# A change to a kernel

A Trainium2 kernel in raw Bass. Each change is traced through the code before it is run; then its result is given, and at the end why.

## The inputs

From the reference program:

~~~python
kernel_name = 'mk_gps_d2_gnn_r8_df8da5'
~~~

The reference program's inputs, by name, type and shape:

~~~text
x: float32 [1250, 512]
src: int32 [20000]
dst: int32 [20000]
L0_gnn_Wl0: float32 [512, 512]
L0_gnn_bl0: float32 [512]
L0_gnn_Wr0: float32 [512, 512]
L0_gnn_Wl1: float32 [512, 512]
L0_gnn_bl1: float32 [512]
L0_gnn_Wr1: float32 [512, 512]
L0_mix_w_qkv: float32 [1536, 512]
L0_mix_w_proj: float32 [512, 512]
L0_mix_b_proj: float32 [512]
L0_mix_w_q: float32 [8, 64]
L0_mix_w_k: float32 [8, 64]
L0_ffn_Wr: float32 [512, 8]
L0_ffn_br: float32 [8]
L0_ffn_W1: float32 [8, 512, 256]
L0_ffn_b1: float32 [8, 256]
L0_ffn_W2: float32 [8, 256, 512]
L0_ffn_b2: float32 [8, 512]
L1_gnn_t_emb: float32 [256]
L1_gnn_W: float32 [512, 512]
L1_gnn_b: float32 [512]
L1_gnn_Wt: float32 [256, 512]
L1_gnn_bt: float32 [512]
L1_mix_Wq: float32 [512, 512]
L1_mix_bq: float32 [512]
L1_mix_Wk: float32 [512, 512]
L1_mix_bk: float32 [512]
L1_mix_Wv: float32 [512, 512]
L1_mix_bv: float32 [512]
L1_mix_Wo: float32 [512, 512]
L1_mix_bo: float32 [512]
L1_mix_gamma: float32 [512]
L1_mix_beta: float32 [512]
L1_ffn_gate_w: float32 [64, 512]
L1_ffn_gate_b: float32 [64]
L1_ffn_w1: float32 [64, 512, 256]
L1_ffn_w3: float32 [64, 512, 256]
L1_ffn_w2: float32 [64, 256, 512]
~~~

## The kernel

This version passes the check below. Parts that the changes do not touch are left out, as marked.

~~~python
from contextlib import ExitStack
import concourse.bass as bass
from concourse import mybir
F32 = mybir.dt.float32
F16 = mybir.dt.float16
BF16 = mybir.dt.bfloat16
I32 = mybir.dt.int32
U32 = mybir.dt.uint32
ALU = mybir.AluOpType
ACT = mybir.ActivationFunctionType
AX = mybir.AxisListType
N, D, EDGES = 1250, 512, 20000
NP = 125
NT = N // NP
KD = D // 128
EC = 125
# ... lines 17 to 25 left out
CH = [(0, 500), (500, 500), (1000, 250)]
# ... lines 27 to 32 stand in the diff
E0, H0 = 8, 256
E1, H1N = 64, 256
GROUPS, GSIZE, TOPG = 8, 8, 4
CAP = 1024
ROUTE_SCALE = 2.5
BANKS = 8
SB = 128
WSETS = 4
# ... lines 41 to 46 left out
CREDIT = 2
class Products:
    def __init__(self):
        self.at, self.order, self.count = {}, [], {"act": 0, "dve": 0}
# ... lines 51 to 54 left out
    def add(self, key, consumer):
        self.count[consumer] += 1
        self.at[key] = (len(self.order), consumer, self.count[consumer])
        self.order.append(key)
        b = self.ring[self.turnof % len(self.ring)]
        self.turnof += 1
        self.banks[key], self.previous[key] = b, self.latest.get(b)
        self.latest[b] = key
    def bank(self, key):
        return self.banks[key]
    def done(self, key):
        return self.at[key][0] + 1
    def used(self, key):
        return self.at[key][1:]
# ... lines 69 to 74 left out
        self.xg, self.ahead, self.unroll, self.deep = xg, ahead, unroll, len(xg)
        self.experts, self.blocks, self.gated = experts, blocks, gated
        self.width = 2 * H1N if gated else H0
        self.parts = 6 if gated else 3
        self.wring, self.hot, self.routes, self.rank = wring, hot, routes, rank
        self.iota128, self.iota_s, self.rows, self.sums, self.b1, self.b2 = iota128, iota_s, rows, sums, b1, b2
        self.r0b, self.idxf, self.gates, self.expert_of, self.cum_i = r0b, idxf, gates, expert_of, cum_i
        self.nload, self.nblk, self.cuma, self.cumb, self.junk, self.bcols = nload, nblk, cuma, cumb, junk, bcols
        self.chosen, self.earlier = chosen, earlier
# ... lines 84 to 133 left out
def plan_products():
    pr = Products()
    def turn(ln):
        for t in range(NT):
            pr.add(("turn", ln, t), "act")
# ... lines 139 to 145 left out
    for key in (("wmix", 0), ("wmix", 1), ("top",), ("wmix", 2), ("spread",), ("wmix", 3)):
# ... lines 147 to 169 left out
    for p in range(KD):
        for c in range(NC):
# ... lines 172 to 186 stand in the diff
def gps_kernel(nc, x, src, dst, ident_d, same_d, head_d, before_d, iota_d, win_d, cols_d, wl0t, wr0t, wl1t, bl1, wr1t,
               wq, wqt, wk, wkt, wv, wprojt, bproj, wr, br, w1e, b1e, w2e, b2e, zeros_d,
               wg, bg, wt, bt, wq1, wk1, bk1, wv1, bv1, wo1, bo1, gamma, beta,
               gwt, gb, w1, w3, w2, xf0_d, y0_d, xf_d, out):
    pr = plan_products()
    with ExitStack() as ctx:
        def sb(name, shape, dt=F32):
            return ctx.enter_context(nc.sbuf_tensor(name, shape, dt))
        def sem(name):
            return ctx.enter_context(nc.semaphore(name))
        X = sb("X", [128, NT, D])
        XN = sb("XN", [128, NT, D])
        XNT = sb("XNT", [128, KD, N])
        AT = sb("AT", [128, NT * N])
        T1 = sb("T1", [128, KD * N])
        T2 = sb("T2", [128, NT * D])
        H1 = sb("H1", [128, NT * D])
        WW = sb("W", [128, 4 * KD * D])
        W = [WW[:, i * KD * D:(i + 1) * KD * D] for i in range(4)]
        SM = sb("SM", [128, 3 * D])
        ident = sb("ident", [128, 128])
        head8 = sb("head8", [128, KD, HEADS])
        cols = sb("cols", [128, 40])
        st = sb("st", [NP, NT, 6])
        mv = sb("mv", [NP, NT, 2])
        nv = sb("nv", [NP, 4, NT])
        small = sb("small", [128, 152])
        psum = [ctx.enter_context(nc.psum_tensor(f"ps{i}", [128, 512], F32)) for i in range(BANKS)]
# ... lines 215 to 228 left out
        w4 = [w.rearrange("p (k d) -> p k d", k=KD) for w in W]
# ... lines 230 to 245 left out
        key = xflat[0:EC, 4420:4744]
# ... lines 247 to 282 left out
        product_done = sem("product_done")
        act_used = sem("act_used")
        dve_used = sem("dve_used")
# ... lines 286 to 295 left out
        centre_ready, head_in = sem("centre_ready"), sem("head_in")
# ... lines 297 to 300 left out
        dstep = sem("dstep")
        var_ready, std_ready, xn_ready = sem("var_ready"), sem("std_ready"), sem("xn_ready")
        L = {}
# ... lines 304 to 319 left out
        rows_out, rows0_out = sem("rows_out"), sem("rows0_out")
# ... lines 321 to 333 stand in the diff
        iota8 = sb("iota8", [NP, 8])
        def pair_of(at, width):
# ... lines 336 to 363 left out
        m0 = Moe("m0", sem, E0, BLOCKS0, False, wring=WW[:, :].rearrange("p (s f) -> p s f", s=WSETS),
# ... lines 365 to 369 left out
                 chosen=T1[0:NP, 4810:4850].bitcast(BF16), earlier=T1[0:NP, 4850:4890].bitcast(BF16),
# ... lines 371 to 374 left out
        btmp = T2[0:NP, 1536:2048]
# ... lines 376 to 382 stand in the diff
        same = W[3][:, 1024:1152]
        bob = W[3][0:NP, 1152:1664]
        gammab, betab = SM[0:NP, 512:1024], SM[0:NP, 1024:1536]
        m1 = Moe("m1", sem, E1, BLOCKS1, True, wring=AT[:, 0:WSETS * 3072].rearrange("p (s f) -> p s f", s=WSETS),
# ... lines 387 to 389 left out
                 route_now=[W[3][0:NP, 840 + 32 * i:870 + 32 * i].bitcast(BF16) for i in range(2)],
# ... lines 391 to 405 stand in the diff
            sp.dma_start(rows_i[:, 0, :], src.rearrange("(r e) -> r e", r=ER)).then_inc(edges_in, 16)
            sp.dma_start(ident[:, :], ident_d).then_inc(const_in, 16)
            sp.dma_start(rowno, iota_d[0:ER, N:N + 2]).then_inc(const_in, 16)
# ... lines 409 to 442 left out
            def expert(m, e, s):
                if m.gated:
# ... lines 445 to 448 left out
                    last, at = w2, 2048
                else:
                    sp.dma_start(m.wring[:, s, 0:1024].rearrange("p (k m) -> p k m", k=KD),
                                 w1e[e].rearrange("a (k p) m -> p (a k) m", p=128)).then_inc(m.ew_in[s], 16)
# ... lines 453 to 462 stand in the diff
                sp.wait_ge(m.table_ready, 1)
                with sp.Fori(1, m.experts // WSETS) as g:
# ... lines 465 to 484 left out
            for r0_ in range(0, N, SB):
                rn = min(SB, N - r0_)
# ... lines 487 to 494 left out
            sp.dma_start(w4[1], wview(wo1)).then_inc(L["wo"], 16)
            sp.wait_ge(product_done, pr.done(("v", NT - 1)))
            sp.dma_start(w4[2], wview(wg)).then_inc(L["wg"], 16)
            sp.dma_start(same, same_d).then_inc(L["same"], 16)
            sp.dma_start(bob, brow(bo1)).then_inc(L["bo"], 16)
# ... lines 500 to 518 stand in the diff
            nc.gpsimd.partition_all_reduce(red, cand, ER, bass.bass_isa.ReduceOp.max).then_inc(lims_red, 1)
            for m in (m0, m1):
                for j, rows in enumerate((m.rows, m.sums[0])):
                    pool.dma_start(rows[N:N + SB, :], zeros_d).then_inc(m.scattered[j], 16)
# ... lines 523 to 527 left out
            def block_loop(m, rows_there):
# ... lines 529 to 580 left out
            for t in range(NT):
# ... lines 582 to 588 stand in the diff
                               ).then_inc(merged, 16)
# ... lines 590 to 598 left out
        def take(eng, key):
            eng.wait_ge(product_done, pr.done(key))
# ... lines 601 to 609 stand in the diff
                    nc.scalar.activation(XNT[:, :, t * NP:(t + 1) * NP],
                                         p[:, 0:KD * NP].rearrange("p (k n) -> p k n", k=KD), ACT.Copy
                                         ).then_inc(act_used, 1)
            def block_loop(m):
# ... lines 614 to 617 left out
                def silu(j, n):
                    act.wait_ge(m.h_done, n)
                    if m.gated:
                        act.wait_ge(m.h_made, n - 2)
                        nc.scalar.activation(sgb[j], psum[B_H[j]][:, 0:H1N], ACT.Silu).then_inc(m.silu_done, 1)
                    else:
                        act.wait_ge(m.h_turned, n - 2)
                        nc.scalar.activation(hrb[j], psum[B_H[j]][:, 0:H0], ACT.Relu).then_inc(m.h_made, 1)
                def move_h(j, n):
                    act.wait_ge(m.h_turned, n)
                    act.wait_ge(m.y_done, n - 2)
                    nc.scalar.activation(htb[j], psum[B_TH][:, 0:H1N], ACT.Copy).then_inc(m.h_moved, 1)
# ... lines 630 to 637 stand in the diff
                        move_h(b % 2, i * u + (b + 1 + CREDIT))
                        silu((b + 1) % 2, i * u + (b + 2 + CREDIT))
# ... lines 640 to 708 left out
            act.wait_ge(stage, S_Z)
# ... lines 710 to 712 left out
            for k in range(KD):
# ... lines 714 to 725 stand in the diff
            step = [0]
            def link(ins):
                step[0] += 1
                ins.then_inc(dstep, 1)
                dve.wait_ge(dstep, step[0])
            V = nc.vector
            def mark(ins):
                step[0] += 1
                ins.then_inc(dstep, 1)
                return step[0]
            summed = [0] * NT
            def stats(rows, t):
                stat_done[0] = mark(V.bn_stats(st[:, t, :], rows[:, t, :]))
            stat_done = [0]
# ... lines 740 to 745 left out
            def newton(v, r, t):
                link(V.tensor_tensor(t, r, r, ALU.mult))
                link(V.tensor_tensor(t, t, v, ALU.mult))
                link(V.tensor_scalar(t, t, -0.5, 1.5, ALU.mult, ALU.add))
                link(V.tensor_tensor(r, r, t, ALU.mult))
# ... lines 751 to 756 left out
            def finish_norm(count):
                dve.wait_ge(dstep, stat_done[0])
                for t in range(NT):
                    last = V.bn_aggr(mv[:, t, :], st[:, t, :])
                link(last)
                rsqrt_var(count)
            def normalize(rows, to):
# ... lines 764 to 787 stand in the diff
                    V.tensor_copy(then[:, 0:1 << i], now[:, 0:1 << i])
# ... lines 789 to 795 stand in the diff
                    link(V.scalar_tensor_tensor(out=m.junk, in0=now, scalar=b, in1=m.nblk, op0=ALU.is_le,
                                                op1=ALU.mult, accum_out=done))
                    link(V.tensor_tensor(first, b, done, ALU.subtract))
                    link(V.tensor_scalar(past, ex, float(m.experts), float(64 * SB), ALU.is_ge, ALU.mult))
                    link(V.scalar_tensor_tensor(out=first, in0=first, scalar=float(SB), in1=past, op0=ALU.mult,
                                                op1=ALU.add))
# ... lines 802 to 816 stand in the diff
                for counter in (m.onehot_made, m.index_ready, m.y_scaled) + ((m.h_made,) if m.gated else ()):
                    dve.sem_inc(counter, CREDIT)
                dve.sem_inc(m.table_ready, 1)
                def one_hot(j, n, b):
# ... lines 821 to 854 left out
                def scale_y(j, n, b, landed):
# ... lines 856 to 863 left out
                    else:
                        V.tensor_tensor(ysb[j], psum[B_Y[j]][:, :], m.b2[:, bass.ds(e * D, D)], ALU.add
# ... lines 866 to 872 stand in the diff
                    indices(b % deep, b + 1 + CREDIT, slice(b, b + 1))
                make_h(0, 1 + CREDIT)
# ... lines 875 to 1120 left out
            lg, l8, li, mask0 = r0[0], r0[1], r0[2], r0[3]
# ... lines 1122 to 1131 left out
            link(V.tensor_copy(l8, li.bitcast(U32)))
            V.tensor_tensor(mask0, iota8[:, :].rearrange("p (a e) -> p a e", a=1).to_broadcast([NP, NT, E0]),
# ... lines 1134 to 1146 stand in the diff
            block_loop(m0)
# ... lines 1148 to 1217 left out
            for k in range(KD):
                for c, (c0, cn) in enumerate(CH):
# ... lines 1220 to 1222 left out
                    if j >= 4:
                        dve.wait_ge(dve_used, pr.used(("attn", (j - 4) // NC, (j - 4) % NC))[1])
                    V.tensor_scalar(b, p[:, 0:cn], 1e-6, None, ALU.max).then_inc(dve_used, 1)
                    dve.wait_ge(dve_used, pr.used(("norm", k, c))[1])
# ... lines 1227 to 1322 stand in the diff
            mm = nc.tensor.matmul
            pe_big = [None] * NG
            def bank(key):
                before = pr.before(key)
                if before:
                    who, n = pr.used(before)
                    pe.wait_ge(used_sem[who], n)
                return psum[pr.bank(key)]
            def turn(ln, between=None):
                for t in range(NT):
                    if between:
                        between(t)
                    pe.wait_ge(xn_ready, NT * ln + t + 1)
                    p = bank(("turn", ln, t))
                    for k in range(KD):
                        last = nc.tensor.transpose(p[:, k * NP:(k + 1) * NP], XN[0:NP, t, k * 128:(k + 1) * 128],
                                                   ident[0:NP, 0:NP])
                    last.then_inc(product_done, 1)
# ... lines 1341 to 1344 left out
                def add(half, t, counts, start=False, stop=False):
                    return mm(p[:, 0:cn], half[0:NP, t, k * 128:(k + 1) * 128], counts[:, t, c0:c0 + cn],
                              start=start, stop=stop, skip_group_check=True)
# ... lines 1348 to 1404 left out
            def tile_product(key, terms, width=D, inc=True):
                p = bank(key)
                n = len(terms) * KD
                i = 0
                t = key[-1]
                for a, w in terms:
                    for k in range(KD):
                        last = mm(p[0:NP, 0:width], a[:, k, t * NP:(t + 1) * NP], w[:, k, :], start=(i == 0),
                                  stop=(i == n - 1))
                        i += 1
                last.then_inc(product_done, 1)
            def cols_product(key, terms, o, c0, cn):
# ... lines 1417 to 1424 left out
                last.then_inc(product_done, 1)
            def ranks(m, key, at, width):
                p = bank(key)[0:NP, 0:width]
                mm(p, before16, m.chosen[:, at:at + width], start=True, stop=False)
                mm(p, ones16.to_broadcast([NP, NP]), m.earlier[:, at:at + width], start=False, stop=True
                   ).then_inc(product_done, 1)
            def load_and_table(m, layer):
                p = bank(("load" + layer,))[:, 0:m.experts]
                mm(p, ones16.to_broadcast([NP, 128]), m.chosen[:, (NT - 1) * m.experts:], start=True, stop=False)
                mm(p, ones16.to_broadcast([NP, 128]), m.earlier[:, (NT - 1) * m.experts:], start=False, stop=True
                   ).then_inc(product_done, 1)
                pe.wait_ge(stage, S_TABLE0 if m is m0 else S_TABLE1)
                p = bank(("table" + layer,))
                for at, i in ((0, 2), (256, 0)):
                    for h, width in ((0, 128), (1, m.blocks - 128)):
# ... lines 1440 to 1445 left out
            def block_loop(m):
# ... lines 1447 to 1451 left out
                def expert(b):
                    return pe.value_load(m.expert_of[:, b], min_val=0, max_val=m.experts - 1)
# ... lines 1454 to 1495 left out
                u, deep, ahead = m.unroll, m.deep, m.ahead
# ... lines 1497 to 1504 stand in the diff
                    for first in range(0, u, 2):
                        find((first + ahead) % 2, i * u + (first + ahead + 1 + CREDIT))
# ... lines 1507 to 1531 left out
            def turn_tile(ln, t):
                pe.wait_ge(xn_ready, NT * ln + t + 1)
                p = bank(("turn", ln, t))
                for k in range(KD):
                    last = nc.tensor.transpose(p[:, k * NP:(k + 1) * NP], XN[0:NP, t, k * 128:(k + 1) * 128],
                                               ident[0:NP, 0:NP])
                last.then_inc(product_done, 1)
# ... lines 1539 to 1692 left out
            for k in range(KD):
                for c, (c0, cn) in enumerate(CH):
                    mm(bank(("norm", k, c))[:, 0:cn], ksb[:, k, :], qc[:, k, c0:c0 + cn], start=True, stop=True
                       ).then_inc(product_done, 1)
                    mm(bank(("attn", k, c))[:, 0:cn], kvb[:, k, :], qc[:, k, c0:c0 + cn], start=True, stop=True
                       ).then_inc(product_done, 1)
                    if k == c == 0:
                        pe.wait_ge(z_ready, NT)
                        pe.wait_ge(z_rest, NT)
# ... lines 1702 to 1732 stand in the diff
    import numpy as np
    import concourse.bacc as bacc
# ... lines 1735 to 1740 left out
    ident = np.eye(128, dtype=np.float32)
# ... lines 1742 to 1744 left out
    before = (np.arange(NP)[:, None] < np.arange(NP)[None, :]).astype(np.float32)
# ... lines 1746 to 1773 left out
    for name, a in named:
        arrays["in_" + name] = a
        args[name] = nc.dram_tensor("in_" + name, a.shape, mybir.dt.from_np(a.dtype), kind="ExternalInput").ap()
    args["xf0_d"] = nc.dram_tensor("layer_norm_rows_0", (N + SB, D), F32).ap()
    args["y0_d"] = nc.dram_tensor("expert_rows_0", (N + SB, D), F32).ap()
    args["xf_d"] = nc.dram_tensor("layer_norm_rows", (N + SB, D), F32).ap()
    args["out"] = nc.dram_tensor("out_0", (N + SB, D), F32, kind="ExternalOutput").ap()
# ... lines 1781 to 1783 left out
~~~

## The check

Each version is built for the chip and then run in the instruction-level simulator with its race detector on. The run must end, and the outputs must be finite and agree with the reference within bounds. A version can fail by a data race, a semaphore race, a deadlock, NaN or inf, wrong values, a read of memory that it has not written, or a refusal by the build. The simulator fills memory that was never written with NaN and refuses most reads of bytes that still belong to an earlier tile.

## Change 1, to the kernel above

~~~diff
--- before.py
+++ after.py
@@ -27,6 +27,8 @@
 NC = len(CH)
 CG = [(0, 350), (350, 350), (700, 350), (1050, 200)]
 NG = len(CG)
+TB = [(0, 6), (6, NT)]
+GATE_CH = [[(0, 500), (500, 250)], [(750, 500)]]
 HEADS, HD = 8, 64
 SCALE = HD ** -0.5
 EPS = 1e-5
@@ -172,15 +174,19 @@
             pr.add(("norm", p, c), "dve")
             pr.add(("attn", p, c), "dve")
             pr.add(("agg2", p, c), "act")
-    for t in range(NT):
-        pr.add(("out", t), "dve")
-    for t in range(NT):
-        pr.add(("gcn", t), "dve")
-    turn(3)
-    for g in range(2):
-        pr.add(("gate", g), "act")
-    for g in range(2):
-        pr.add(("pos", g), "dve")
+    for b, (t0, t1) in enumerate(TB):
+        for t in range(t0, t1):
+            pr.add(("out", t), "dve")
+        for t in range(t0, t1):
+            pr.add(("gcn", t), "dve")
+    for b, (t0, t1) in enumerate(TB):
+        for t in range(t0, t1):
+            pr.add(("turn", 3, t), "act")
+        for c in range(len(GATE_CH[b])):
+            pr.add(("gate", b, c), "act")
+        pr.add(("score", b), "act")
+    pr.add(("pos", 0), "dve")
+    pr.add(("pos", 1), "dve")
     pr.add(("load1",), "dve")
     pr.add(("table1",), "dve")
     return pr
@@ -321,13 +327,14 @@
         x_ready = sem("x_ready")
         z_ready, xb_ready, xg_ready = sem("z_ready"), sem("xb_ready"), sem("xg_ready")
         gcnb_ready = sem("gcnb_ready")
+        u_ready, ug_ready, gates_in, gates_split = sem("u_ready"), sem("ug_ready"), sem("gates_in"), sem("gates_split")
         exp_ready, map_ready = sem("exp_ready"), sem("map_ready")
         soft_in, soft_out = sem("soft_in"), sem("soft_out")
         q_in, q_ready = sem("q_in"), sem("q_ready")
         mask_ready = sem("mask_ready")
         routes_filled, norm0_ready = sem("routes_filled"), sem("norm0_ready")
         stage = sem("stage")
-        S_MASK0, S_TABLE0, S_Z, S_LAST, S_TABLE1 = 1, 2, 3, 4, 5
+        S_MASK0, S_TABLE0, S_Z, S_LAST, S_TABLE1 = 1, 2, 3, 4, 6
         routerw = SM[:, 1280:1312].rearrange("p (k e) -> p k e", k=KD)
         r0 = [H1[0:NP, i * 80:(i + 1) * 80].rearrange("p (t e) -> p t e", t=NT) for i in range(6)]
         brb = H1[0:NP, 480:488]
@@ -376,7 +383,7 @@
         kr, vr, qc = xraw, h1r, t1c
         z16, aggc = x16, H1[:, 0:KD * N].rearrange("p (k n) -> p k n", k=KD)
         otc = XNT
-        yr = AT[0:NP, 0:NT * D].rearrange("p (t d) -> p t d", t=NT)
+        yr = XN[0:NP]
         staged = [W[0][:, 512 * i:512 * (i + 1)] for i in range(4)]
         kvb = W[3][:, 0:512].rearrange("p (k m) -> p k m", k=KD)
         ksb = W[3][:, 512:1024].rearrange("p (k m) -> p k m", k=KD)
@@ -391,15 +398,19 @@
                  chosen=T2[0:NP, 1920:2240].bitcast(BF16), earlier=T2[0:NP, 2240:2560].bitcast(BF16),
                  xg=xg + [XN[:, i, :] for i in range(2)], ahead=AHEAD1, unroll=UNROLL1,
                  **tables((W[1], 512), E1, BLOCKS1), **small_of(W[3], 600, 4))
-        g1 = [H1[0:NP, i * 640:(i + 1) * 640] for i in range(8)]
+        g1 = ([H1[0:NP, i * 640:(i + 1) * 640] for i in range(3)]
+              + [H1[0:NP, 1920 + 80 * i:2000 + 80 * i] for i in range(4)])
+        gate_cols = H1[0:E1, 2560:2560 + N]
         g2 = [T2[0:NP, i * 640:(i + 1) * 640] for i in range(8)]
         gwv = W[0][:, 0:256].rearrange("p (k e) -> p k e", k=KD)
-        gbb = W[1][0:NP, 0:64]
+        gbb = W[0][0:NP, 256:320]
         def group_count(eng, m):
             eng.wait_ge(m.table_ready, 1)
             blocks = eng.value_load(m.cum_i[:, m.experts - 1:m.experts], min_val=m.experts,
                                     max_val=m.blocks - m.ahead - m.unroll)
             return eng.snap((blocks + (m.unroll - 1)) // m.unroll)
+        def sel_cols(t0, t1):
+            return g2[2].rearrange("p (t e) -> p e t", t=NT)[:, :, t0:t1]
         @block.sync
         def _(sp):
             sp.dma_start(rows_i[:, 1, :], dst.rearrange("(r e) -> r e", r=ER)).then_inc(edges_in, 16)
@@ -453,10 +464,11 @@
                     last, at = w2e, 1024
                 sp.dma_start(m.wring[:, s, at:at + 1024].rearrange("p (k o) -> p k o", k=2),
                              last[e].rearrange("a (k p) m -> p (a k) m", p=128)).then_inc(m.ew_in[s], 16)
-            def experts_loop(m):
+            def experts_loop(m, begun=False):
                 loads = 48 if m.gated else 32
                 for s_ in range(WSETS):
-                    expert(m, slice(s_, s_ + 1), s_)
+                    if not begun:
+                        expert(m, slice(s_, s_ + 1), s_)
                     if s_:
                         sp.wait_ge(m.ew_in[s_ - 1], loads)
                         sp.sem_inc(m.weights_arrived, 1)
@@ -500,19 +512,26 @@
             sp.wait_ge(dve_used, pr.used(("v", NT - 1))[1])
             sp.dma_start(gammab, brow(gamma)).then_inc(L["gamma"], 16)
             sp.dma_start(betab, brow(beta)).then_inc(L["beta"], 16)
-            sp.wait_ge(product_done, pr.done(("gcn", NT - 1)))
+            sp.wait_ge(dve_used, pr.used(("attn", KD - 1, NC - 1))[1])
             sp.dma_start(gwv, wview(gwt)).then_inc(L["gw"], 16)
             sp.dma_start(gbb, brow(gb)).then_inc(L["gb"], 16)
             sp.dma_start(before_m, before_d).then_inc(L["before"], 16)
             sp.dma_start(m1.iota_s, iota_d[0:NP, 0:SB]).then_inc(L["before"], 16)
-            for t in range(NT):
-                sp.wait_ge(x_ready, t + 1)
-                sp.dma_start(out[t * NP:(t + 1) * NP, :], X[0:NP, t, :]).then_inc(rows_out, 16)
-            for t in range(NT):
-                sp.wait_ge(xn_ready, 3 * NT + t + 1)
-                sp.dma_start(xf_d[t * NP:(t + 1) * NP, :], XN[0:NP, t, :]).then_inc(rows_out, 16)
-            experts_loop(m1)
-            sp.wait_ge(rows_out, 16 * 2 * NT)
+            sp.wait_ge(product_done, pr.done(("agg2", KD - 1, NC - 1)))
+            for s_ in range(WSETS):
+                expert(m1, slice(s_, s_ + 1), s_)
+            def store_rows(to, rows, t):
+                for r0_, rn in ((0, 112), (112, NP - 112)):
+                    sp.dma_start(to[t * NP + r0_:t * NP + r0_ + rn, :], rows[r0_:r0_ + rn, t, :]).then_inc(rows_out, 16)
+            for t0, t1 in TB:
+                for t in range(t0, t1):
+                    sp.wait_ge(x_ready, t + 1)
+                    store_rows(out, X, t)
+                for t in range(t0, t1):
+                    sp.wait_ge(xn_ready, 3 * NT + t + 1)
+                    store_rows(xf_d, XN, t)
+            experts_loop(m1, True)
+            sp.wait_ge(rows_out, 16 * 4 * NT)
         @block.gpsimd
         def _(pool):
             pool.wait_ge(lims_cand, 1)
@@ -582,7 +601,20 @@
                 nc.gpsimd.tensor_tensor(X[0:NP, t, :], X[0:NP, t, :], gcnb, ALU.add).then_inc(xg_ready, 1)
             pool.wait_ge(product_done, pr.done(("agg2", KD - 1, NC - 1)))
             fill_routes(m1)
-            block_loop(m1, (rows_out, 16 * 2 * NT))
+            for t in range(NT):
+                pool.wait_ge(u_ready, t + 1)
+                nc.gpsimd.tensor_tensor(XN[0:NP, t, :], XN[0:NP, t, :], gammab, ALU.mult).then_inc(ug_ready, 1)
+            for b, (t0, t1) in enumerate(TB):
+                pool.wait_ge(gates_in, b + 1)
+                gate = sel_cols(t0, t1)
+                parts = [m1.routes[:, :, t0:t1, i] for i in range(3, 6)]
+                for i in range(3):
+                    nc.gpsimd.tensor_copy(parts[i], gate).then_inc(gates_split, 1)
+                    if i < 2:
+                        pool.wait_ge(gates_split, 5 * b + 2 * i + 1)
+                        nc.gpsimd.tensor_tensor(gate, gate, parts[i], ALU.subtract).then_inc(gates_split, 1)
+                        pool.wait_ge(gates_split, 5 * b + 2 * i + 2)
+            block_loop(m1, (rows_out, 16 * 4 * NT))
             pool.sem_inc(m1.pool_passed, 1)
             for a, b in ((0, 640), (640, 1200), (1200, N)):
                 pool.dma_start(out[a:b, :], xf0_d[a:b, :], accum_op=ALU.add, max_dma_last_dim=4 * D
@@ -601,9 +633,12 @@
             return psum[pr.bank(key)]
         @block.scalar
         def _(act):
-            def roots(ln):
+            def roots(ln, t0=0, t1=NT):
                 act.wait_ge(var_ready, ln + 1)
-                nc.scalar.activation(nv[:, 1, :], nv[:, 0, :], ACT.Sqrt).then_inc(std_ready, 1)
+                nc.scalar.activation(nv[:, 1, t0:t1], nv[:, 0, t0:t1], ACT.Sqrt).then_inc(std_ready, 1)
+            def centre(to, rows, t, done):
+                nc.scalar.activation(to[0:NP, t, :], rows[0:NP, t, :], ACT.Identity, bias=nv[:, 3, t:t + 1],
+                                     scale=nv[:, 2, t:t + 1]).then_inc(done, 1)
             def turned(ln):
                 for t in range(NT):
                     p = take(act, ("turn", ln, t))
@@ -630,8 +665,8 @@
                 for counter in (m.x_moved, m.h_moved, m.silu_done if m.gated else m.h_made):
                     act.sem_inc(counter, CREDIT)
                 move_x(0, 1 + CREDIT)
+                silu(0, 1 + CREDIT)
                 move_x(1, 2 + CREDIT)
-                silu(0, 1 + CREDIT)
                 u = m.unroll
                 with act.Fori(0, group_count(act, m)) as i:
                     for b in range(u):
@@ -714,12 +749,31 @@
                 for c, (c0, cn) in enumerate(CH):
                     p = take(act, ("agg2", k, c))
                     nc.scalar.activation(aggc[:, k, c0:c0 + cn], p[:, 0:cn], ACT.Copy, scale=1 / XSCALE).then_inc(act_used, 1)
-            roots(4)
-            roots(5)
-            turned(3)
-            for g in range(2):
-                p = take(act, ("gate", g))
-                nc.scalar.activation(g1[0][:, 320 * g:320 * g + 320], p[0:NP, 0:320], ACT.Sigmoid).then_inc(act_used, 1)
+            def gates(b):
+                t0, t1 = TB[b]
+                for t in range(t0, t1):
+                    p = take(act, ("turn", 3, t))
+                    nc.scalar.activation(XNT[:, :, t * NP:(t + 1) * NP],
+                                         p[:, 0:KD * NP].rearrange("p (k n) -> p k n", k=KD), ACT.Copy
+                                         ).then_inc(act_used, 1)
+                for c, (c0, cn) in enumerate(GATE_CH[b]):
+                    p = take(act, ("gate", b, c))
+                    nc.scalar.activation(gate_cols[:, c0:c0 + cn], p[0:E1, 0:cn], ACT.Sigmoid).then_inc(act_used, 1)
+                p = take(act, ("score", b))
+                nc.scalar.activation(g1[0][:, E1 * t0:E1 * t1], p[0:NP, 0:E1 * (t1 - t0)], ACT.Copy
+                                     ).then_inc(act_used, 1)
+            for b, (t0, t1) in enumerate(TB):
+                roots(4 + 2 * b, t0, t1)
+                act.wait_ge(centre_ready, 2 + 2 * b)
+                for t in range(t0, t1):
+                    centre(XN, yr, t, u_ready)
+                if b:
+                    gates(b - 1)
+                roots(5 + 2 * b, t0, t1)
+                act.wait_ge(centre_ready, 3 + 2 * b)
+                for t in range(t0, t1):
+                    centre(XN, X, t, xn_ready)
+            gates(len(TB) - 1)
             block_loop(m1)
         @block.vector
         def _(dve):
@@ -764,24 +818,24 @@
                 for t in range(NT):
                     V.tensor_scalar(to[0:NP, t, :], rows[:, t, :], mv[:, t, 0:1], nv[:, 2, t:t + 1],
                                     ALU.subtract, ALU.mult).then_inc(xn_ready, 1)
-            def sum_before(m, mask):
-                e = m.experts
+            def begin_sum(m):
                 V.tensor_copy(before16, before_m)
                 V.memset(ones16, 1.0)
-                V.memset(m.earlier[:, 0:e], 0.0)
-                link(V.tensor_copy(m.chosen, mask))
-                for t in range(1, NT):
+                link(V.memset(m.earlier[:, 0:m.experts], 0.0))
+            def add_sum(m, mask, t0, t1):
+                e = m.experts
+                link(V.tensor_copy(m.chosen[:, t0 * e:t1 * e], mask))
+                for t in range(t0 + 1, min(t1 + 1, NT)):
                     link(V.tensor_tensor(m.earlier[:, t * e:(t + 1) * e], m.earlier[:, (t - 1) * e:t * e],
                                          m.chosen[:, (t - 1) * e:t * e], ALU.add))
                 dve.sem_inc(stage, 1)
-            def block_table(m, layer, most, gate=None):
+            def block_table(m, layer, most, between=None):
                 p = take(dve, ("load" + layer,))
-                V.tensor_scalar(m.nload, p[:, 0:m.experts], float(most), None, ALU.min).then_inc(dve_used, 1)
+                V.tensor_scalar(m.nload, p[:, 0:m.experts], float(most), 1.0 / SB, ALU.min, ALU.mult
+                                ).then_inc(dve_used, 1)
                 dve.wait_ge(dve_used, pr.used(("load" + layer,))[1])
-                link(V.tensor_scalar(m.nblk, m.nload, float(SB), 1.0, ALU.is_gt, ALU.add))
-                for i in range(2, -(-most // SB)):
-                    link(V.scalar_tensor_tensor(out=m.nblk, in0=m.nload, scalar=float(SB * i), in1=m.nblk,
-                                                op0=ALU.is_gt, op1=ALU.add))
+                link(V.tensor_scalar(m.nload, m.nload, 0.5 - 0.5 / SB, 8388608.0, ALU.add, ALU.add))
+                link(V.tensor_scalar(m.nblk, m.nload, -8388608.0, 1.0, ALU.add, ALU.max))
                 link(V.tensor_copy(m.cuma, m.nblk))
                 now, then = m.cuma, m.cumb
                 for i in range((m.experts - 1).bit_length()):
@@ -789,7 +843,7 @@
                     link(V.tensor_tensor(then[:, 1 << i:], now[:, 1 << i:], now[:, 0:m.experts - (1 << i)], ALU.add))
                     now, then = then, now
                 link(V.tensor_copy(m.cum_i, now[0:1, :]))
-                for h in range(2):
+                for h in range(-(-m.blocks // 128)):
                     ex, done, first, past = (m.bcols[:, 4 * h + i:4 * h + i + 1] for i in range(4))
                     b = lane[:, h:h + 1]
                     link(V.tensor_scalar(m.junk, now, b, 0.0, ALU.is_le, ALU.add, accum_out=ex))
@@ -802,15 +856,11 @@
                     link(V.tensor_scalar(ex, ex, float(m.experts - 1), None, ALU.min))
                 dve.sem_inc(stage, 1)
                 V.tensor_copy(m.iota128, m.iota_s)
+                if between:
+                    between()
                 dve.wait_ge(routes_filled, (NT + 2) * (1 if m is m0 else 2))
-                if gate is not None:
-                    link(V.tensor_copy(m.routes[:, :, :, 3], gate))
-                    link(V.tensor_tensor(gate, gate, m.routes[:, :, :, 3], ALU.subtract))
-                    link(V.tensor_copy(m.routes[:, :, :, 4], gate))
-                    link(V.tensor_tensor(gate, gate, m.routes[:, :, :, 4], ALU.subtract))
-                    link(V.tensor_copy(m.routes[:, :, :, 5], gate))
                 p = take(dve, ("table" + layer,))
-                V.tensor_copy(m.r0b, p[0:NP, 0:m.blocks])
+                V.tensor_scalar(m.r0b, p[0:NP, 0:m.blocks], 1.0, None, ALU.add)
                 V.tensor_copy(m.expert_of, p[0:1, 256:256 + m.blocks]).then_inc(dve_used, 1)
                 dve.wait_ge(dve_used, pr.used(("table" + layer,))[1])
             def block_loop(m):
@@ -866,7 +916,9 @@
                                         ).then_inc(m.y_scaled, 1)
                 one_hot(0, 1 + CREDIT, slice(0, 1))
                 u, deep, ahead = m.unroll, m.deep, m.ahead
-                for b in range(ahead):
+                indices(0, 1 + CREDIT, slice(0, 1))
+                one_hot(1, 2 + CREDIT, slice(1, 2))
+                for b in range(1, ahead):
                     one_hot((b + 1) % 2, b + 2 + CREDIT, slice(b + 1, b + 2))
                     if b >= deep:
                         dve.wait_ge(m.gathered[b % deep], 16 * (b // deep))
@@ -1134,13 +1186,13 @@
                             l8[:, :, 0:1].to_broadcast([NP, NT, E0]), ALU.is_equal).then_inc(mask_ready, 1)
             dve.wait_ge(mask_ready, 1)
             dve.wait_ge(L["before0"], 16)
-            sum_before(m0, mask0.rearrange("p t e -> p (t e)"))
+            begin_sum(m0)
+            add_sum(m0, mask0.rearrange("p t e -> p (t e)"), 0, NT)
             p = take(dve, ("pos0",))
             V.tensor_scalar(r0[4], p[0:NP, 0:80].rearrange("p (t e) -> p t e", t=NT), 1.0, None, ALU.add
                             ).then_inc(dve_used, 1)
             dve.wait_ge(dve_used, pr.used(("pos0",))[1])
             link(V.tensor_tensor(m0.rank.rearrange("p (e t) -> p t e", t=NT), r0[4], mask0, ALU.mult))
-            V.tensor_scalar(m0.rank, m0.rank, -1.0, None, ALU.add)
             dve.wait_ge(L["iota0"], 16)
             block_table(m0, "0", N)
             dve.wait_ge(L["b2"], 16)
@@ -1227,96 +1279,135 @@
                     link(V.reciprocal(b, b))
                     p = take(dve, ("attn", k, c))
                     V.tensor_tensor(otc[:, k, c0:c0 + cn], p[:, 0:cn], b, ALU.mult).then_inc(dve_used, 1)
-            for t in range(NT):
-                p = take(dve, ("out", t))
-                dve.wait_ge(xb_ready, t + 1)
-                summed[t] = mark(V.tensor_tensor(yr[:, t, :], p[0:NP, :], XN[0:NP, t, :], ALU.add))
-                dve.wait_ge(dstep, summed[t])
-                dve.sem_inc(dve_used, 1)
-                if t:
-                    stats(yr, t - 1)
-            stats(yr, NT - 1)
-            finish_norm(5)
-            dve.wait_ge(L["gamma"], 16)
-            centred = [0] * NT
-            for t in range(NT + 2):
-                if t < NT:
-                    centred[t] = mark(V.scalar_tensor_tensor(out=yr[:, t, :], in0=yr[:, t, :], scalar=mv[:, t, 0:1],
-                                                             in1=gammab, op0=ALU.subtract, op1=ALU.mult))
+            root_no, centre_no = [4], [1]
+            def finish_part(t0, t1):
+                dve.wait_ge(dstep, stat_done[0])
+                for t in range(t0, t1):
+                    last = V.bn_aggr(mv[:, t, :], st[:, t, :])
+                link(last)
+                V.tensor_scalar(nv[:, 0, t0:t1], mv[:, t0:t1, 1], EPS, None, ALU.add).then_inc(var_ready, 1)
+                root_no[0] += 1
+                dve.wait_ge(std_ready, root_no[0])
+                link(V.reciprocal(nv[:, 2, t0:t1], nv[:, 1, t0:t1]))
+                newton(nv[:, 0, t0:t1], nv[:, 2, t0:t1], nv[:, 1, t0:t1])
+                V.scalar_tensor_tensor(out=nv[:, 3, t0:t1], in0=mv[:, t0:t1, 0], scalar=-1.0, in1=nv[:, 2, t0:t1],
+                                       op0=ALU.mult, op1=ALU.mult).then_inc(centre_ready, 1)
+            def mixed(t0, t1):
+                for t in range(t0, t1):
+                    p = take(dve, ("out", t))
+                    dve.wait_ge(xb_ready, t + 1)
+                    summed[t] = mark(V.tensor_tensor(yr[:, t, :], p[0:NP, :], XN[0:NP, t, :], ALU.add))
+                    dve.wait_ge(dstep, summed[t])
+                    dve.sem_inc(dve_used, 1)
+                    if t > t0:
+                        stats(yr, t - 1)
+                stats(yr, t1 - 1)
+                finish_part(t0, t1)
+            def passed(t0, t1):
+                for t in range(t0, t1):
                     p = take(dve, ("gcn", t))
                     dve.wait_ge(xg_ready, t + 1)
                     V.scalar_tensor_tensor(out=X[0:NP, t, :], in0=p[0:NP, :], scalar=cntc[:, t:t + 1],
                                            in1=X[0:NP, t, :], op0=ALU.mult, op1=ALU.add).then_inc(dve_used, 1)
-                if 1 <= t <= NT:
-                    u = t - 1
-                    dve.wait_ge(dstep, centred[u])
-                    dve.wait_ge(dve_used, pr.used(("gcn", u))[1])
-                    V.scalar_tensor_tensor(out=X[0:NP, u, :], in0=yr[:, u, :], scalar=nv[:, 2, u:u + 1],
-                                           in1=X[0:NP, u, :], op0=ALU.mult, op1=ALU.add).then_inc(x_ready, 1)
-                if t >= 2:
-                    dve.wait_ge(x_ready, t - 1)
-                    stats(X[0:NP], t - 2)
-            finish_norm(6)
-            normalize(X[0:NP], XN)
+            def joined(t0, t1):
+                for t in range(t0, t1):
+                    dve.wait_ge(ug_ready, t + 1)
+                    dve.wait_ge(dve_used, pr.used(("gcn", t))[1])
+                    V.tensor_tensor(X[0:NP, t, :], X[0:NP, t, :], XN[0:NP, t, :], ALU.add).then_inc(x_ready, 1)
+                    if t > t0:
+                        dve.wait_ge(x_ready, t)
+                        stats(X[0:NP], t - 1)
+                dve.wait_ge(x_ready, t1)
+                stats(X[0:NP], t1 - 1)
+                finish_part(t0, t1)
+            score, s, top2, gs_, g8_, gi_, gm_ = g1
+            mask_, kept_, sel_ = g2[0], g2[1], g2[2]
             def by_tile(v, e=E1):
-                return v[:, 0:NT * e].rearrange("p (t e) -> p t e", t=NT)
-            score, s, top2, gs, g8, gi, gm, pen = (v for v in g1)
-            dve.wait_ge(L["gw"], 16)
-            dve.wait_ge(L["gb"], 16)
-            dve.wait_ge(act_used, pr.used(("gate", 1))[1])
-            link(V.tensor_tensor(by_tile(s), by_tile(score),
-                                 gbb.rearrange("p (a e) -> p a e", a=1).to_broadcast([NP, NT, E1]), ALU.add))
-            for i in range(NT * GROUPS):
-                last = V.max(top2[:, 8 * i:8 * i + 8], s[:, 8 * i:8 * i + 8])
-            link(last)
-            t3 = top2.rearrange("p (i j) -> p i j", j=8)
-            link(V.tensor_tensor(gs[:, 0:80].rearrange("p (i j) -> p i j", j=1), t3[:, :, 0:1], t3[:, :, 1:2], ALU.add))
-            for t in range(NT):
-                last = V.max(g8[:, 8 * t:8 * t + 8], gs[:, 8 * t:8 * t + 8])
-            link(last)
-            for t in range(NT):
-                last = V.max_index(gi[:, 8 * t:8 * t + 8].bitcast(U32), g8[:, 8 * t:8 * t + 8], gs[:, 8 * t:8 * t + 8])
-            link(last)
-            link(V.tensor_copy(g8[:, 0:80], gi[:, 0:80].bitcast(U32)))
-            i8 = iota8[:, :].rearrange("p (a e) -> p a e", a=1).to_broadcast([NP, NT, 8])
-            gmv, gsv, g8v = by_tile(gm, 8), by_tile(gs, 8), by_tile(g8, 8)
-            link(V.tensor_tensor(gmv, i8, g8v[:, :, 0:1].to_broadcast([NP, NT, 8]), ALU.is_equal))
-            for j in range(1, TOPG):
-                link(V.tensor_tensor(gsv, i8, g8v[:, :, j:j + 1].to_broadcast([NP, NT, 8]), ALU.is_equal))
-                link(V.tensor_tensor(gmv, gmv, gsv, ALU.add))
-            link(V.tensor_scalar(gm[:, 0:80], gm[:, 0:80], 1e30, -1e30, ALU.mult, ALU.add))
-            s3 = s.rearrange("p (i j) -> p i j", j=8)
-            link(V.tensor_tensor(s3, s3, gm[:, 0:80].rearrange("p (i j) -> p i j", j=1).to_broadcast([NP, 80, 8]),
-                                 ALU.add))
-            for t in range(NT):
-                last = V.max(g8[:, 8 * t:8 * t + 8], s[:, E1 * t:E1 * t + E1])
-            link(last)
-            rep, mask, sel = g2[0], g2[1], g2[2]
-            for t in range(NT):
-                last = V.match_replace(rep[:, E1 * t:E1 * t + E1], g8[:, 8 * t:8 * t + 8], s[:, E1 * t:E1 * t + E1],
-                                       -3e38)
-            link(last)
-            V.tensor_scalar(mask, rep, -2e38, None, ALU.is_le).then_inc(mask_ready, 1)
-            dve.wait_ge(mask_ready, 2)
-            dve.wait_ge(L["before"], 32)
-            sum_before(m1, mask)
-            link(V.tensor_tensor(sel, score, mask, ALU.mult))
-            link(V.tensor_reduce(gs[:, 0:NT], by_tile(sel), AX.X, ALU.add))
-            link(V.reciprocal(gs[:, 0:NT], gs[:, 0:NT]))
-            link(V.tensor_scalar(gs[:, 0:NT], gs[:, 0:NT], ROUTE_SCALE, None, ALU.mult))
-            link(V.tensor_tensor(by_tile(sel), by_tile(sel),
-                                 gs[:, 0:NT].rearrange("p (t a) -> p t a", a=1).to_broadcast([NP, NT, E1]), ALU.mult))
-            for g in range(2):
-                p = take(dve, ("pos", g))
-                V.tensor_scalar(pen[:, 320 * g:320 * g + 320], p[0:NP, 0:320], 1.0, None, ALU.add)
-                V.tensor_scalar(rep[:, 320 * g:320 * g + 320], p[0:NP, 0:320], float(CAP), None, ALU.is_lt
-                                ).then_inc(dve_used, 1)
+                return v.rearrange("p (t e) -> p t e", e=e)
+            def choose(b):
+                t0, t1 = TB[b]
+                n = t1 - t0
+                wide, narrow = slice(E1 * t0, E1 * t1), slice(8 * t0, 8 * t1)
+                gs, g8, gi, gm = (v[:, narrow] for v in (gs_, g8_, gi_, gm_))
+                sc, rep = s[:, wide], sel_[:, wide]
+                if b == 0:
+                    dve.wait_ge(L["gb"], 16)
+                dve.wait_ge(act_used, pr.used(("score", b))[1])
+                link(V.tensor_tensor(by_tile(sc), by_tile(score[:, wide]),
+                                     gbb.rearrange("p (a e) -> p a e", a=1).to_broadcast([NP, n, E1]), ALU.add))
+                for i in range(n * GROUPS):
+                    at = E1 * t0 + 8 * i
+                    last = V.max(top2[:, at:at + 8], s[:, at:at + 8])
+                link(last)
+                t3 = top2[:, wide].rearrange("p (i j) -> p i j", j=8)
+                link(V.tensor_tensor(gs.rearrange("p (i j) -> p i j", j=1), t3[:, :, 0:1], t3[:, :, 1:2], ALU.add))
+                for t in range(n):
+                    last = V.max(g8[:, 8 * t:8 * t + 8], gs[:, 8 * t:8 * t + 8])
+                link(last)
+                for t in range(n):
+                    last = V.max_index(gi[:, 8 * t:8 * t + 8].bitcast(U32), g8[:, 8 * t:8 * t + 8],
+                                       gs[:, 8 * t:8 * t + 8])
+                link(last)
+                link(V.tensor_copy(g8, gi.bitcast(U32)))
+                i8 = iota8[:, :].rearrange("p (a e) -> p a e", a=1).to_broadcast([NP, n, 8])
+                gmv, gsv, g8v = by_tile(gm, 8), by_tile(gs, 8), by_tile(g8, 8)
+                link(V.tensor_tensor(gmv, i8, g8v[:, :, 0:1].to_broadcast([NP, n, 8]), ALU.is_equal))
+                for j in range(1, TOPG):
+                    link(V.tensor_tensor(gsv, i8, g8v[:, :, j:j + 1].to_broadcast([NP, n, 8]), ALU.is_equal))
+                    link(V.tensor_tensor(gmv, gmv, gsv, ALU.add))
+                link(V.tensor_scalar(gm, gm, 1e30, -1e30, ALU.mult, ALU.add))
+                s3 = sc.rearrange("p (i j) -> p i j", j=8)
+                link(V.tensor_tensor(s3, s3, gm.rearrange("p (i j) -> p i j", j=1).to_broadcast([NP, 8 * n, 8]),
+                                     ALU.add))
+                for t in range(t0, t1):
+                    last = V.max(g8_[:, 8 * t:8 * t + 8], s[:, E1 * t:E1 * t + E1])
+                link(last)
+                for t in range(t0, t1):
+                    last = V.match_replace(sel_[:, E1 * t:E1 * t + E1], g8_[:, 8 * t:8 * t + 8],
+                                           s[:, E1 * t:E1 * t + E1], -3e38)
+                link(last)
+                V.tensor_scalar(mask_[:, wide], rep, -2e38, None, ALU.is_le).then_inc(mask_ready, 1)
+                dve.wait_ge(mask_ready, 2 + b)
+                if b == 0:
+                    dve.wait_ge(L["before"], 32)
+                    begin_sum(m1)
+                add_sum(m1, mask_[:, wide], t0, t1)
+            def weigh(b):
+                t0, t1 = TB[b]
+                n = t1 - t0
+                wide = slice(E1 * t0, E1 * t1)
+                gs = gs_[:, t0:t1]
+                link(V.tensor_tensor(sel_[:, wide], score[:, wide], mask_[:, wide], ALU.mult))
+                link(V.tensor_reduce(gs, by_tile(sel_[:, wide]), AX.X, ALU.add))
+                link(V.reciprocal(gs, gs))
+                link(V.tensor_scalar(gs, gs, ROUTE_SCALE, None, ALU.mult))
+                link(V.tensor_tensor(by_tile(sel_[:, wide]), by_tile(sel_[:, wide]),
+                                     gs.rearrange("p (t a) -> p t a", a=1).to_broadcast([NP, n, E1]), ALU.mult))
+            def keep(b):
+                t0, t1 = TB[b]
+                wide = slice(E1 * t0, E1 * t1)
+                p = take(dve, ("pos", b))[0:NP, 0:E1 * (t1 - t0)]
+                link(V.scalar_tensor_tensor(out=kept_[:, wide], in0=p, scalar=float(CAP), in1=mask_[:, wide],
+                                            op0=ALU.is_lt, op1=ALU.mult))
+                V.tensor_tensor(sel_[:, wide], sel_[:, wide], kept_[:, wide], ALU.mult).then_inc(gates_in, 1)
+                V.scalar_tensor_tensor(out=m1.rank.rearrange("p (e t) -> p t e", t=NT)[:, t0:t1, :], in0=by_tile(p),
+                                       scalar=1.0, in1=by_tile(kept_[:, wide]), op0=ALU.add, op1=ALU.mult
+                                       ).then_inc(dve_used, 1)
+            mixed(*TB[0])
+            passed(*TB[0])
+            joined(*TB[0])
+            mixed(*TB[1])
+            passed(*TB[1])
+            joined(*TB[1])
+            choose(0)
+            weigh(0)
+            keep(0)
+            choose(1)
+            weigh(1)
+            keep(1)
+            block_table(m1, "1", CAP)
             dve.wait_ge(dve_used, pr.used(("pos", 1))[1])
-            link(V.tensor_tensor(sel, sel, rep, ALU.mult))
-            link(V.tensor_tensor(rep, rep, mask, ALU.mult))
-            link(V.tensor_tensor(m1.rank.rearrange("p (e t) -> p t e", t=NT), by_tile(pen), by_tile(rep), ALU.mult))
-            link(V.tensor_scalar(m1.rank, m1.rank, -1.0, None, ALU.add))
-            block_table(m1, "1", CAP, by_tile(sel).rearrange("p t e -> p e t"))
+            dve.wait_ge(gates_split, 5 * len(TB))
             block_loop(m1)
         @block.tensor
         def _(pe):
@@ -1497,8 +1588,8 @@
                 for b in range(ahead):
                     find(b % 2, b + 1 + CREDIT)
                 turn_x(0, 1 + CREDIT, 0, 16)
+                hidden(0, 1 + CREDIT, expert(slice(0, 1)))
                 turn_x(1, 2 + CREDIT, 1, 16)
-                hidden(0, 1 + CREDIT, expert(slice(0, 1)))
                 odd = pe.alloc_register(f"odd{m.experts}")
                 pe.reg_mov(odd, expert(slice(1, 2)))
                 with pe.Fori(0, group_count(pe, m)) as i:
@@ -1702,31 +1793,36 @@
                     gather_piece("agg2", z16, k, c)
             pe.wait_ge(dve_used, pr.used(("attn", KD - 1, NC - 1))[1])
             pe.wait_ge(L["wo"], 16)
-            for t in range(NT):
-                tile_product(("out", t), [(otc, w4[1])])
             pe.wait_ge(act_used, pr.used(("agg2", KD - 1, NC - 1))[1])
             pe.wait_ge(L["wg"], 16)
-            for t in range(NT):
-                tile_product(("gcn", t), [(aggc, w4[2])])
-            def gate(t):
-                g, j = divmod(t, 5)
-                if t == 0:
-                    pe.wait_ge(L["gw"], 16)
-                if j == 0:
-                    bank(("gate", g))
-                p = psum[pr.bank(("gate", g))]
-                pe.wait_ge(act_used, pr.used(("turn", 3, t))[1])
-                for k in range(KD):
-                    last = mm(p[0:NP, j * E1:(j + 1) * E1], XNT[:, k, t * NP:(t + 1) * NP], gwv[:, k, :],
-                              start=(k == 0), stop=(k == KD - 1))
-                if j == 4:
+            for t0, t1 in TB:
+                for t in range(t0, t1):
+                    tile_product(("out", t), [(otc, w4[1])])
+                for t in range(t0, t1):
+                    tile_product(("gcn", t), [(aggc, w4[2])])
+            def gate(b):
+                t0, t1 = TB[b]
+                for t in range(t0, t1):
+                    turn_tile(3, t)
+                pe.wait_ge(L["gw"], 16)
+                for c, (c0, cn) in enumerate(GATE_CH[b]):
+                    p = bank(("gate", b, c))
+                    pe.wait_ge(act_used, pr.used(("turn", 3, min(t1, -(-(c0 + cn) // NP)) - 1))[1])
+                    for k in range(KD):
+                        last = mm(p[0:E1, 0:cn], gwv[:, k, :], XNT[:, k, c0:c0 + cn], start=(k == 0),
+                                  stop=(k == KD - 1))
                     last.then_inc(product_done, 1)
-            turn(3, lambda t: gate(t - 4) if 4 <= t < 8 else None)
-            for t in range(4, NT):
-                gate(t)
-            pe.wait_ge(stage, S_LAST)
-            for g in range(2):
-                ranks(m1, ("pos", g), 320 * g, 320)
+                p = bank(("score", b))
+                pe.wait_ge(act_used, pr.used(("gate", b, len(GATE_CH[b]) - 1))[1])
+                for t in range(t0, t1):
+                    last = nc.tensor.transpose(p[0:NP, E1 * (t - t0):E1 * (t - t0 + 1)],
+                                               gate_cols[:, t * NP:(t + 1) * NP], ident[0:E1, 0:E1])
+                last.then_inc(product_done, 1)
+            gate(0)
+            gate(1)
+            for b, (t0, t1) in enumerate(TB):
+                pe.wait_ge(stage, S_LAST + b)
+                ranks(m1, ("pos", b), E1 * t0, E1 * (t1 - t0))
             load_and_table(m1, "1")
             block_loop(m1)
 def kernel(x, src, dst, **w):
~~~

### Trace

1. Hunks in order.
 - Constants: TB splits tiles 6/4; GATE_CH gives gate columns.
 - Plan: out, gcn, turn 3, gate, score and pos are reordered by block.
 - Semaphores: u_ready, ug_ready, gates_in and gates_split are new; S_TABLE1 becomes 6.
 - Buffers: yr moves from AT to XN; g1 and gate_cols lie in H1; gbb moves from W[1] to W[0].
 - SP: gate constants and the first m1 experts load earlier; row stores split 112+13.
 - Pool: multiplies XN by gammab, splits the gates, waits rows_out at 16*4*NT.
 - ACT: roots take slices; centre and gates(b) are new; prologue silu moves.
 - DVE: begin_sum/add_sum, a new block_table, index order, m0 rank without -1, then the mixed/passed/joined/choose/weigh/keep tail.
 - PE: hidden(0) moves, out/gcn run by block, gate and score are new.

2. Plan order against the engines. The plan's DVE entries run out 0-5, gcn 0-5, out 6-9, gcn 6-9, pos 0, pos 1, load1, table1. DVE runs mixed, passed, joined per block, then keep(0), keep(1), block_table. They agree. The plan's ACT entries are turn 0-5, two gates, score 0, turn 6-9, one gate, score 1, matching `gates(b)`. PE issues in the same order. Counts hold.

3. Do the block waits close a cycle? PE finishes all out and gcn tiles before gate(0). ACT runs roots(4), centre on 0-5, roots(5), centre, roots(6), centre on 6-9, gates(0), roots(7), centre, gates(1). DVE runs both joined blocks before choose(0). gate(0) needs xn_ready 31..36, given once joined(0) ends. roots(6) needs var_ready 7 from mixed(1), which needs only out 6-9. pos 0 needs stage 4 from choose(0), and keep(0) precedes choose(1). No cycle.

4. Norm counters. `root_no` starts at 4, so the waits are std_ready 5,6,7,8; roots(4..7) wait for var_ready 5..8. ACT waits for centre_ready 2,3,4,5, four increments after one earlier, whose line is left out. joined(0) rewrites nv[2] only after ug_ready, hence after every u_ready of the block, so ACT's reads of nv[2] and nv[3] are over.

5. XN in place. DVE writes yr tile t after `xb_ready`; ACT centres after centre_ready; Pool multiplies after u_ready; DVE adds after ug_ready; ACT rewrites XN after the next centre_ready, following every joined read. SP and PE read after xn_ready. The tile's own chain is ordered.

6. The Pool multiply has a second operand: `nc.gpsimd.tensor_tensor(XN[0:NP, t, :], XN[0:NP, t, :], gammab, ALU.mult)`. The writer of gammab is `sp.dma_start(gammab, brow(gamma)).then_inc(L["gamma"], 16)`. The old consumer was DVE, after `dve.wait_ge(L["gamma"], 16)`; the diff deletes that line with the loop. Which line orders the DMA before Pool's read now? The Pool hunk waits for product_done of agg2, then `u_ready`. No added line waits on L["gamma"].

7. Could order arrive indirectly? u_ready comes from ACT's centre, which depends on DVE statistics, PE products and nv; none consumes gammab. SP issues gammab and then betab, and later waits only for dve_used and product_done before the weight loads; SP never waits on L["gamma"]. The Trainium skill's DMA page says completion is not FIFO per issuing engine and that only the full semaphore count shows that data landed. Pool lines 529 to 580 are left out, but before the change DVE was the visible reader of gammab and held the wait. The printed lines leave the DMA write and the Pool read unordered.

8. Other removed waits. L["gw"] left DVE, and PE keeps `pe.wait_ge(L["gw"], 16)` before gwv. L["gb"] stays in choose(0), and L["before"] at 32 stays before begin_sum. betab's readers are not printed.

9. PSUM and H1. aggc is H1[:,0:5000], and gate_cols and score overlay it. ACT writes them after product_done of gate products, issued after every gcn product, and PE completes matmuls in order. gate_cols spans 2560..3810, and the g1 pieces end at 2240. Gate output is p[0:64, 0:500], one bank; score is 6*64=384 columns. Waits for turn: chunk (500,250) waits for tile 5, and (750,500) for tile 9. Closed.

10. Sums. add_sum(0,6) fills earlier 1..6; add_sum(6,10) fills 7..9; pos 0 reads columns 0..383 while DVE later writes other columns. Stage goes 4, 5, then table1 at 6. Matches.

11. Arithmetic. For count 128q, q+0.49609 rounds to q; for 128q+1, q+0.50391 rounds to q+1. max with 1 matches the old count. rank loses its -1 and r0b gains +1, so the difference printed is unchanged.

12. gates_split: per block copy, sub, copy, sub, copy gives 5; the waits 1,2,3,4 match, and DVE waits for 10. DVE's choose(1) touches sel_ columns 384.. while Pool reads 0..383. Row stores: 10*2*2 DMAs of 16 make 640 = 16*4*NT.

13. Earlier loads. AT loads wait for the last agg2 product, and yr no longer lies there. before_m and m1.iota_s load while out products still read W[1]; their placement is left out, so nothing is claimed. The prologue swaps keep each producer ahead of its consumer: hidden(0) needs move_x(0), and silu(0) needs hidden(0).

14. Weighing: the counters, banks and arithmetic close. One access does not: Pool's gammab read lost L["gamma"] when the multiply left DVE. The load would probably land early, so values may be right, yet the race detector would see an unordered write and read. The forecast is a data race, with the left-out Pool lines as the remaining doubt.

Verdict before the run: it fails with a data race (chance of passing: 40 in 100).

### Result

The version failed with a semaphore race.

~~~text
SemaphoreRace: The program ends on core 0 but no engine of the core is ordered after these semaphore increments. Wait for each on core 0 before the program ends (a plain Pool drain also waits for Pool's own DMAs):
  semaphore $171 in_gamma: SP (I-258) (incremented it to 16)
~~~

## Trying a fix

Steps 6 and 7 found this. in_gamma is `L["gamma"]`, brought to 16 by SP's gammab load (I-258). The program ends with no engine ordered after it, because the diff deletes DVE's wait. Pool, the new reader of gammab, has to wait for 16.

~~~diff
--- before.py
+++ after.py
@@ -602,4 +602,5 @@
             pool.wait_ge(product_done, pr.done(("agg2", KD - 1, NC - 1)))
             fill_routes(m1)
+            pool.wait_ge(L["gamma"], 16)
             for t in range(NT):
                 pool.wait_ge(u_ready, t + 1)
~~~

The wait puts Pool after the full increment of 16 and before its first read of gammab, so the unordered semaphore closes. SP issues the load after the v products, and nothing printed makes that depend on Pool's multiply, so no new cycle is seen. The remaining risk is a second fault that this message hid, in the earlier weight loads or the left-out lines. A pass is likely. Chance of passing: 85 in 100.

The patched version passed the check.

The pass confirms that the wait ends the report and bears out that `in_gamma` is the semaphore of `L["gamma"]`, an identity which the try took from a left-out naming line. It cures the fault: Pool reads `gammab` after the full count (not run on a chip). ACT could wait instead before its first `centre(XN, yr, t, u_ready)`, since Pool follows `u_ready`.

## Why change 1 failed

The deciding rule comes from the message: some engine must be ordered after each DMA's increment before the program ends. Before the change, DVE's wait met it and also guarded the read.

The Trainium skill's DMA page says only the full semaphore count shows that data has landed. The load is issued much earlier and would likely be in place (not run).

The trace in hindsight. The cause was reached in steps 6 and 7, but step 14 picked the wrong class, "the forecast is a data race".

It assumed that Pool's read of `gammab` was unordered and that this would be what the checker reports. Step 7 already held the other reading: "SP never waits on L["gamma"]", and no printed line of the failing version does. With the only visible wait deleted, the increment itself has no waiter, and the check's list names a semaphore race beside a data race. No step asked what follows for the semaphore. The message mentions no data race.

Step 3 is too short where it says `roots(6)` needs `mixed(1)`, "which needs only out 6-9". DVE reaches `mixed(1)` after `joined(*TB[0])`, which needs Pool's `ug_ready`, `gcn` products and ACT's `roots(5)`. These all precede `roots(6)`. `mixed(1)` itself also waits for `xb_ready`, whose increments are not printed. The patched version ran to its end, so the absence of a cycle stands. Step 11 speaks of "the difference printed", but the lines that use `m.rank` and `m.r0b` together are left out; the printed lines show only that both values rise by one. The trace named no second fault, and the patched version passed without another repair.

To carry over. When a change moves the consumer of a DMA-loaded buffer to another engine and deletes the old loop, list the waits deleted with it. If one was the only wait on that load's semaphore, the increment at program end and perhaps the new read may be left unordered, and the semaphore fault may be what the checker reports.
